# A change to a kernel

A Trainium2 kernel in Tile for eight cores. Each change is traced through the code before it is run; then its result is given, and at the end why.

## The inputs

From the reference program:

~~~python
kernel_name = 'mk_adj_seq_d1_adj_r2_a7f8b7'
~~~

The reference program's inputs, by name, type and shape, before any split over the cores:

~~~text
x: bfloat16 [8, 1024, 256]
adj: bfloat16 [8, 1024, 1024]
L0_gnn_Wq: bfloat16 [256, 256]
L0_gnn_bq: bfloat16 [256]
L0_gnn_Wk: bfloat16 [256, 256]
L0_gnn_bk: bfloat16 [256]
L0_gnn_Wv: bfloat16 [256, 256]
L0_gnn_bv: bfloat16 [256]
L0_gnn_Wo: bfloat16 [256, 256]
L0_gnn_bo: bfloat16 [256]
L0_gnn_gamma: bfloat16 [256]
L0_gnn_beta: bfloat16 [256]
~~~

## The kernel

This version passes the check below.

~~~python
import math
import concourse.bass as bass
from concourse import mybir
from concourse.libnrt import ArmIdentity, PhysicalAddress, get_dma_mask_from_physical
from concourse.masks import make_identity
BF = mybir.dt.bfloat16
F32 = mybir.dt.float32
AF = mybir.ActivationFunctionType
OP = mybir.AluOpType
N, D, H, DK = 1024, 256, 8, 32
NT = N // 128
CH = [(0, 2), (2, 2), (4, 2), (6, 1), (7, 1)]
SCALE = 1.0 / math.sqrt(DK)
LOGICAL = [ArmIdentity(k, n=128).logical for k in range(128)]
def input_shard_spec():
    b = ("core_a", "core_b", "hbm")
    return {"x": (b, None, None), "adj": (b, None, None)}
def kernel(tc, ins, outs):
    nc = tc.nc
    x, adj, out = ins["x"][:, :, :], ins["adj"][:, :, :], outs[0][:, :, :]
    W = {k: ins["L0_gnn_W" + k][:, :] for k in "qkvo"}
    B = {k: ins["L0_gnn_b" + k][:] for k in "qkvo"}
    with (
        tc.tile_pool(name="const", bufs=1) as cp,
        tc.tile_pool(name="work", bufs=8) as wp,
        tc.tile_pool(name="small", bufs=4) as sp,
        tc.tile_pool(name="ps_s", bufs=3, space=bass.MemoryType.PSUM) as ps_s,
        tc.tile_pool(name="ps_o", bufs=1, space=bass.MemoryType.PSUM) as ps_o,
        tc.tile_pool(name="ps_m", bufs=1, space=bass.MemoryType.PSUM) as ps_m,
    ):
        ident = cp.tile([128, 128], BF, name="ident")
        make_identity(nc, ident[:])
        xr = x[0].rearrange("(p t) d -> p t d", t=NT)
        ar = adj[0].rearrange("(p t) k -> p t k", t=NT)
        xs = [cp.tile([128, 2, D], BF, name=f"xs{i}") for i in range(4)]
        wn = {k: cp.tile([128, 2, D], BF, name=f"wn_{k}") for k in "qkvo"}
        adjn = [cp.tile([128, nt, N], BF, name=f"adjn{c}") for c, (_, nt) in enumerate(CH)]
        bqk = cp.tile([4, 128], BF, name="bqk")
        bv2 = cp.tile([2, 128], BF, name="bv2")
        bo = cp.tile([1, D], BF, name="bo")
        gb = cp.tile([128, 2, D], BF, name="gb")
        def load_x(eng, i):
            eng.dma_start(xs[i][:], xr[:, 2 * i : 2 * i + 2, :])
        def load_w(eng, k):
            eng.dma_start(wn[k][:], W[k].rearrange("(a p) d -> p a d", p=128))
        def load_adj(eng, c):
            t0, nt = CH[c]
            eng.dma_start(adjn[c][:], ar[:, t0 : t0 + nt, :])
        load_x(nc.sync, 0)
        nc.scalar.dma_start(wn["k"][:, 0, :], W["k"][0:128, :])
        nc.sync.dma_start(wn["q"][:, 0, :], W["q"][0:128, :])
        nc.scalar.dma_start(bqk[0:2, :], B["q"].rearrange("(g p) -> g p", p=128))
        nc.scalar.dma_start(bqk[2:4, :], B["k"].rearrange("(g p) -> g p", p=128))
        load_x(nc.sync, 1)
        load_x(nc.sync, 2)
        load_x(nc.sync, 3)
        load_w(nc.sync, "v")
        load_adj(nc.sync, 0)
        nc.sync.dma_start(wn["k"][:, 1, :], W["k"][128:256, :])
        nc.sync.dma_start(wn["q"][:, 1, :], W["q"][128:256, :])
        load_adj(nc.sync, 1)
        load_w(nc.sync, "o")
        nc.sync.dma_start(bv2[:], B["v"].rearrange("(g p) -> g p", p=128))
        nc.sync.dma_start(bo[:], B["o"].unsqueeze(0))
        nc.sync.dma_start(gb[:, 0, :], ins["L0_gnn_gamma"][:].unsqueeze(0).to_broadcast([128, D]))
        nc.sync.dma_start(gb[:, 1, :], ins["L0_gnn_beta"][:].unsqueeze(0).to_broadcast([128, D]))
        for c in range(2, len(CH)):
            load_adj(nc.sync, c)
        one = cp.tile([128, 128], BF, name="one")
        nc.vector.memset(one[:], 1.0)
        mhalf = cp.tile([128, 2], F32, name="mhalf")
        nc.vector.memset(mhalf[:], -0.5)
        warm = sp.tile([128, 1], F32, name="warm")
        nc.scalar.activation(warm[:], mhalf[:, 0:1], AF.Exp)
        wT = {k: cp.tile([128, 2, D], BF, name=f"wT_{k}") for k in "qkvo"}
        xT = cp.tile([128, 2, N], BF, name="xT")
        qT = cp.tile([128, 2, N], BF, name="qT")
        kT = cp.tile([128, 2, N], BF, name="kT")
        v_sb = cp.tile([128, NT, H, DK + 1], BF, name="v_sb")
        nc.vector.memset(v_sb[:, :, :, DK : DK + 1], 1.0)
        adjT = [cp.tile([128, NT, nt, 128], BF, name=f"adjT{c}") for c, (_, nt) in enumerate(CH)]
        bT = cp.tile([128, 4], F32, name="bT")
        bvT = cp.tile([128, 2], BF, name="bvT")
        brow = cp.tile([1, D], BF, name="brow")
        onat = [cp.tile([128, nt, 2, 128], BF, name=f"onat{c}") for c, (_, nt) in enumerate(CH)]
        oT = [cp.tile([128, 2, nt * 128], BF, name=f"oT{c}") for c, (_, nt) in enumerate(CH)]
        ysb = [cp.tile([128, nt, D], BF, name=f"ysb{c}") for c, (_, nt) in enumerate(CH)]
        recv = [cp.tile([128, 8, nt * D], BF, name=f"recv{c}") for c, (_, nt) in enumerate(CH)]
        outv = out.rearrange("r (p t) d -> p r t d", t=NT)
        S_, V_ = nc.scalar, nc.vector
        LAST = len(CH) - 1
        fins = {}
        def ps(pool, shape, dt):
            if pool == "s":
                return ps_s.tile(shape, dt, name="s_ps", tag="s")
            if pool == "o":
                return ps_o.tile(shape, dt, name="o_ps", tag="o")
            return ps_m.tile(shape, dt, name="m_ps", tag="m")
        def evict(eng, dst, src, bias=None):
            if eng is nc.scalar:
                if bias is None:
                    nc.scalar.copy(dst, src)
                else:
                    nc.scalar.activation(dst, src, AF.Identity, bias=bias)
            elif bias is None:
                nc.vector.tensor_copy(dst, src)
            else:
                nc.vector.tensor_scalar(dst, src, bias, None, op0=OP.add)
        def w_mm(pt, k, gs):
            for a in range(2):
                for n, g in enumerate(gs):
                    nc.tensor.transpose(
                        pt[:, a, n * 128 : (n + 1) * 128], wn[k][:, g, a * 128 : (a + 1) * 128], ident[:]
                    )
        def x_mm(pt, i):
            for a in range(2):
                for j in range(2):
                    nc.tensor.transpose(
                        pt[:, a, j * 128 : (j + 1) * 128], xs[i][:, j, a * 128 : (a + 1) * 128], ident[:]
                    )
        def proj_mm(pp, k, g, i):
            for a in range(2):
                nc.tensor.matmul(
                    pp, wT[k][:, a, g * 128 : (g + 1) * 128], xT[:, a, i * 256 : (i + 1) * 256], start=(a == 0), stop=(a == 1)
                )
        def w_step(k, pool="m"):
            pt = ps(pool, [128, 2, 256], BF)
            w_mm(pt, k, [0, 1])
            return lambda: evict(V_, wT[k][:], pt[:])
        def wkq1_step():
            pt = ps("m", [128, 2, 2, 128], BF)
            w_mm(pt[:, 0], "k", [1])
            w_mm(pt[:, 1], "q", [1])
            def ev():
                evict(V_, wT["k"][:, :, 128:256], pt[:, 0])
                evict(V_, wT["q"][:, :, 128:256], pt[:, 1])
            return ev
        def p_step(k, g, pairs, pool="m", eng=V_):
            pp = ps(pool, [128, len(pairs) * 256], F32)
            for n, i in enumerate(pairs):
                proj_mm(pp[:, n * 256 : (n + 1) * 256], k, g, i)
            dst = (kT if k == "k" else qT)[:, g, pairs[0] * 256 : (pairs[-1] + 1) * 256]
            col = (2 if k == "k" else 0) + g
            return lambda: evict(eng, dst, pp[:], bias=bT[:, col : col + 1])
        def v_step(i, pool="m"):
            pp = ps(pool, [128, 2, D], F32)
            for j in range(2):
                for a in range(2):
                    nc.tensor.matmul(
                        pp[:, j, :], xT[:, a, (2 * i + j) * 128 : (2 * i + j + 1) * 128], wT["v"][:, a, :],
                        start=(a == 0), stop=(a == 1),
                    )
            return lambda: evict(
                V_, v_sb[:, 2 * i : 2 * i + 2, :, 0:DK], pp[:].rearrange("p t (h d) -> p t h d", h=H)
            )
        def brow_step():
            pt = ps("m", [128, 2], BF)
            nc.tensor.transpose(pt[:], bv2[:], ident[0:2, 0:2])
            nc.vector.tensor_copy(bvT[:], pt[:])
            pb = ps("m", [1, D], F32)
            for a in range(2):
                nc.tensor.matmul(pb[:], bvT[:, a : a + 1], wT["o"][:, a, :], start=(a == 0), stop=False)
            nc.tensor.matmul(pb[:], one[0:1, 0:1], bo[:], start=False, stop=True)
            return lambda: evict(V_, brow[:], pb[:])
        def adj_step(c, hf, pool="m"):
            nt = CH[c][1]
            nj = 8 // nt
            pt = ps(pool, [128, nj, nt, 128], BF)
            src = adjn[c][:].rearrange("p t (k j) -> p t j k", j=NT)
            for j in range(nj):
                for t in range(nt):
                    nc.tensor.transpose(pt[:, j, t, :], src[:, t, hf * nj + j, :], ident[:])
            return lambda: nc.vector.tensor_scalar(
                adjT[c][:, hf * nj : hf * nj + nj, :, :], pt[:], 1e-8, None, op0=OP.max
            )
        def o_step(c, gs, pool="m"):
            nt = CH[c][1]
            pt = ps(pool, [128, len(gs), nt, 128], BF)
            for n, g in enumerate(gs):
                for t in range(nt):
                    nc.tensor.transpose(pt[:, n, t, :], onat[c][:, t, g, :], ident[:])
            return lambda: evict(
                V_, oT[c][:, gs[0] : gs[-1] + 1, :], pt[:].rearrange("p g t q -> p g (t q)")
            )
        pys = {}
        def y_res(c, pool="m"):
            t0, nt = CH[c]
            py = pys[c] = ps(pool, [128, nt, D], F32)
            for t in range(nt):
                tt = t0 + t
                nc.tensor.matmul(py[:, t, :], ident[:], xs[tt // 2][:, tt % 2, :], start=(t == 0), stop=False,
                                 skip_group_check=True)
                nc.tensor.matmul(py[:, t, :], one[0:1, 0:128], brow[:], start=False, stop=False, skip_group_check=True)
        def y_proj(c, gs):
            nt = CH[c][1]
            for t in range(nt):
                for g in gs:
                    nc.tensor.matmul(
                        pys[c][:, t, :], oT[c][:, g, t * 128 : (t + 1) * 128], wT["o"][:, g, :],
                        start=False, stop=(g == 1), skip_group_check=True,
                    )
        lns, pows = {}, {}
        def ln_a(c):
            nt = CH[c][1]
            st = sp.tile([128, nt, 6], F32, name="st")
            lns[c] = st
            for t in range(nt):
                nc.vector.bn_stats(st[:, t, :], pys[c][:, t, :])
        def ln_b(c):
            nt = CH[c][1]
            py, st = pys[c], lns[c]
            mv = sp.tile([128, nt, 2], F32, name="mv")
            rs = sp.tile([128, nt], F32, name="rs")
            z = sp.tile([128, nt, D], F32, name="z")
            for t in range(nt):
                nc.vector.bn_aggr(mv[:, t, :], st[:, t, :])
            nc.vector.tensor_scalar(rs[:], mv[:, :, 1], 1e-5, None, op0=OP.add)
            pows[c] = lambda: nc.gpsimd.tensor_tensor(rs[:], rs[:], mhalf[:, 0:nt], op=OP.pow)
            for t in range(nt):
                nc.vector.scalar_tensor_tensor(
                    z[:, t, :], py[:, t, :], mv[:, t, 0:1], gb[:, 0, :], op0=OP.subtract, op1=OP.mult
                )
            def fin():
                for t in range(nt):
                    nc.vector.scalar_tensor_tensor(
                        ysb[c][:, t, :], z[:, t, :], rs[:, t : t + 1], gb[:, 1, :], op0=OP.mult, op1=OP.add
                    )
            fins[c] = fin
        with tc.collective(
            replica_groups=[list(range(8))], shared_outs=[r[:] for r in recv], sems=len(CH)
        ) as cc:
            def exchange(c):
                t0, nt = CH[c]
                for arm in tc.SwitchCoreId([mybir.EngineType.Pool, mybir.EngineType.SP], n=128):
                    me = arm.logical % 8
                    base = int(arm) // 8 * 8
                    zero = next(PhysicalAddress.from_phys(k) for k in range(base, base + 8) if LOGICAL[k] % 8 == 0)
                    if me:
                        cc.remote_dma(
                            recv[c][:, me, :],
                            ysb[c][:].rearrange("p t d -> p (t d)"),
                            remote_sem=cc.sems[c],
                            pid=zero.pnc,
                            routing_id=zero.rid,
                            dma_engine_mask=get_dma_mask_from_physical(arm.pa.phys, zero.phys),
                        )
                    else:
                        total = sum(
                            bin(get_dma_mask_from_physical(k, zero.phys)).count("1")
                            for k in range(base, base + 8)
                            if k != zero.phys
                        )
                        if c == 0:
                            cc.wait_entry_barrier(synchronizes=[recv[0][:]])
                        cc.wait_inc(cc.sems[c], total, acquire=[recv[c][:]])
                        nc.sync.dma_start(outv[:, 0, t0 : t0 + nt, :], ysb[c][:])
                        nc.sync.dma_start(
                            outv[:, 1:8, t0 : t0 + nt, :],
                            recv[c][:, 1:8, :].rearrange("p r (t d) -> p r t d", t=nt),
                        )
            bats = []
            for c, (t0, nt) in enumerate(CH):
                for g in range(2):
                    nb = 2 * nt
                    bats += [(c, g, i, nb) for i in range(nb)]
            n = len(bats)
            sps, pes, pms, ops = {}, {}, {}, {}
            fill = [None]
            def score(b):
                c, g, i, nb = bats[b]
                t0, nt = CH[c]
                nk = NT // nb
                s = [ps("s", [128, 2, nk, nt * 128], F32) for _ in range(2)]
                for k2 in range(nk):
                    kt = i * nk + k2
                    for h in range(4):
                        r = h * DK
                        nc.tensor.matmul(
                            s[h // 2][:, h % 2, k2, :],
                            kT[r : r + DK, g, kt * 128 : (kt + 1) * 128],
                            qT[r : r + DK, g, t0 * 128 : (t0 + nt) * 128],
                            start=True,
                            stop=True,
                        )
                sps[b] = s
            def soft(b):
                pes[b] = wp.tile([128, 4, 512], BF, name="pe")
                s = sps.pop(b)
                for lo, hi in [(0, 2), (2, 4)] if b < n - 1 else [(0, 2), (2, 3), (3, 4)]:
                    pr = lo // 2
                    nc.scalar.activation(
                        pes[b][:, lo:hi, :],
                        s[pr][:, lo - 2 * pr : hi - 2 * pr].rearrange("p h k q -> p h (k q)"),
                        AF.Exp,
                        scale=SCALE,
                    )
            def mask(b, eng, lo, hi):
                c, g, i, nb = bats[b]
                nt = CH[c][1]
                nk = NT // nb
                if b not in pms:
                    pms[b] = wp.tile([128, 4, nk, nt * 128], BF, name="pm")
                eng.tensor_tensor(
                    pms[b][:, lo:hi].rearrange("p h k q -> p h (k q)"),
                    pes[b][:, lo:hi, :],
                    adjT[c][:, i * nk : (i + 1) * nk, :, :]
                    .rearrange("p k t q -> p (k t q)")
                    .unsqueeze(1)
                    .to_broadcast([128, hi - lo, 512]),
                    op=OP.mult,
                )
            def pv(b):
                c, g, i, nb = bats[b]
                nt = CH[c][1]
                nk = NT // nb
                if i == 0:
                    full = ps("o", [128, 512], F32)
                    ops[c, g] = full[:, 0 : nt * 4 * (DK + 1)].rearrange("p (t h d) -> p t h d", t=nt, h=4)
                    fill[0] = full
                o, pm = ops[c, g], pms[b]
                for h in range(4):
                    for k2 in range(nk):
                        kt = i * nk + k2
                        for t in range(nt):
                            nc.tensor.matmul(
                                o[:, t, h, :],
                                pm[:, h, k2, t * 128 : (t + 1) * 128],
                                v_sb[:, kt, g * 4 + h, :],
                                start=(i == 0 and k2 == 0 and h == 0 and t == 0),
                                stop=(i == nb - 1 and k2 == nk - 1 and h == 3 and t == nt - 1),
                                skip_group_check=True,
                            )
                if 3 < b < n - 2:
                    for _ in range(0):
                        nc.tensor.matmul(
                            fill[0][:, 384:512], ident[:], ident[:], start=False, stop=False, skip_group_check=True
                        )
            def norm(b):
                c, g, i, nb = bats[b]
                nt = CH[c][1]
                if i == nb - 1:
                    o = ops[c, g]
                    rc = sp.tile([128, nt, 4, 1], F32, name="rc")
                    nc.vector.reciprocal(rc[:], o[:, :, :, DK : DK + 1])
                    nc.vector.tensor_tensor(
                        onat[c][:, :, g, :].rearrange("p t (h d) -> p t h d", h=4),
                        o[:, :, :, 0:DK],
                        rc[:].to_broadcast([128, nt, 4, DK]),
                        op=OP.mult,
                    )
            ET = mybir.EngineType
            with tc.manual_schedule(engines={ET.PE, ET.DVE, ET.Activation, ET.Pool}):
                wu = ps("m", [128, 512], F32)
                for _ in range(16):
                    nc.tensor.matmul(wu[:, 0:128], one[:], one[:], start=True, stop=True)
                wk0 = ps("s", [128, 2, 128], BF)
                w_mm(wk0, "k", [0])
                evict(V_, wT["k"][:, :, 0:128], wk0[:])
                x0 = ps("s", [128, 2, 256], BF)
                x_mm(x0, 0)
                evict(S_, xT[:, :, 0:256], x0[:])
                wq0 = ps("s", [128, 2, 128], BF)
                w_mm(wq0, "q", [0])
                evict(V_, wT["q"][:, :, 0:128], wq0[:])
                x1 = ps("o", [128, 2, 256], BF)
                x_mm(x1, 1)
                bp = ps("m", [128, 4], BF)
                nc.tensor.transpose(bp[:], bqk[:], ident[0:4, 0:4])
                nc.vector.tensor_copy(bT[:], bp[:])
                kp = ps("s", [128, 256], F32)
                proj_mm(kp[:], "k", 0, 0)
                qp = ps("s", [128, 256], F32)
                proj_mm(qp[:], "q", 0, 0)
                evict(V_, kT[:, 0, 0:256], kp[:], bias=bT[:, 2:3])
                evict(S_, qT[:, 0, 0:256], qp[:], bias=bT[:, 0:1])
                evict(V_, xT[:, :, 256:512], x1[:])
                x2 = ps("s", [128, 2, 2, 512], BF)
                x_mm(x2[:, 0, :, 0:256], 2)
                x_mm(x2[:, 0, :, 256:512], 3)
                evict(V_, xT[:, :, 512:1024], x2[:, 0, :, 0:512])
                score(0)
                p_step("k", 0, [1])()
                w_mm(x2[:, 1, :, 0:256], "v", [0, 1])
                evict(V_, wT["v"][:], x2[:, 1, :, 0:256])
                A, C = {}, {}
                A[0] = [lambda: p_step("k", 0, [2, 3], "o")]
                C[0] = [lambda: adj_step(0, 0)]
                A[1] = [lambda: v_step(0, "o"), wkq1_step]
                C[1] = [lambda: adj_step(0, 1, "o")]
                A[2] = [lambda: p_step("k", 1, [0, 1]), lambda: p_step("q", 1, [0, 1], "o", S_)]
                C[2] = [lambda: v_step(1)]
                A[3] = [lambda: p_step("k", 1, [2, 3])]
                C[3] = [lambda: v_step(2, "o")]
                A[4] = [lambda: p_step("q", 0, [1])]
                C[4] = [lambda: v_step(3, "o")]
                A[5] = [lambda: adj_step(1, 0)]
                A[6] = [lambda: adj_step(1, 1)]
                A[7] = [lambda: w_step("o")]
                C[7] = [brow_step]
                A[8] = [lambda: p_step("q", 0, [2, 3])]
                C[8] = [lambda: p_step("q", 1, [2, 3])]
                PV = {5: [0, 1], 6: [2, 3], 7: [4, 5]}
                nxt = 6
                for w in range(8, n + 2):
                    PV[w] = []
                    while nxt <= w - 2 and nxt < n and len(PV[w]) < 2:
                        PV[w].append(nxt)
                        nxt += 1
                def put(d, w, f):
                    d.setdefault(w, []).append(f)
                D1, D2, X = {}, {}, {}
                def step2(w, f):
                    put(C, w, lambda: put(D1, w + 1, f()))
                f = 0
                for c, (t0, nt) in enumerate(CH):
                    nb = 2 * nt
                    if c > 1:
                        w = f - (4 if c == LAST else 2)
                        for hf in range(nt):
                            step2(w + hf, lambda c=c, hf=hf: adj_step(c, hf))
                    e = f + 2 * nb + 1
                    if c < LAST:
                        step2(e + 1, lambda c=c: o_step(c, [0, 1]))
                    if c < LAST - 1:
                        put(C, e + 2, lambda c=c: y_res(c))
                        put(C, e + 3, lambda c=c: y_proj(c, [0, 1]))
                        put(D1, e + 4, lambda c=c: ln_a(c))
                        put(D2, e + 4, lambda c=c: ln_b(c))
                        put(X, e + 4, lambda c=c: pows[c]())
                        put(D2, e + 5, lambda c=c: fins[c]())
                        put(X, e + 5, lambda c=c: exchange(c))
                    f += 2 * nb
                p, l = LAST - 1, LAST
                def dmask(b):
                    if b < n - 1:
                        mask(b, nc.vector, 2 if pool2(b) else 1, 4)
                    else:
                        mask(b, nc.vector, 1, 2)
                        mask(b, nc.vector, 2, 3)
                        mask(b, nc.vector, 3, 4)
                def pool2(b):
                    return b < 5 or b < n - 2 and (b % 2 == 0 or b > n - 6)
                for w in range(n):
                    soft(w)
                    if w + 1 < n:
                        score(w + 1)
                    evs = [fn() for fn in A.get(w, [])]
                    for fn in D1.get(w, []):
                        fn()
                    if evs:
                        evs.pop(0)()
                    if w:
                        dmask(w - 1)
                    for e in evs:
                        e()
                    pvs = PV.get(w, [])
                    for b in pvs[:1]:
                        pv(b)
                        norm(b)
                    for fn in D2.get(w, []):
                        fn()
                    for fn in C.get(w, []):
                        e = fn()
                        if e:
                            e()
                    for b in pvs[1:]:
                        pv(b)
                        norm(b)
                    mask(w, nc.gpsimd, 0, 2 if pool2(w) else 1)
                    for fn in X.get(w, []):
                        fn()
                y_res(p, "s")
                y_res(l)
                y_proj(p, [0, 1])
                pv(n - 2)
                dmask(n - 1)
                o_step(l, [0], "s")()
                ln_a(p)
                pv(n - 1)
                y_proj(l, [0])
                ln_b(p)
                pows[p]()
                norm(n - 1)
                o_step(l, [1], "s")()
                y_proj(l, [1])
                fins[p]()
                exchange(p)
                ln_a(l)
                ln_b(l)
                pows[l]()
                fins[l]()
                exchange(l)
~~~

## The check

Each version is built for the chip and then run in the instruction-level simulator with its race detector on. The run must end, and the outputs must be finite and agree with the reference within bounds. A version can fail by a data race, a semaphore race, a deadlock, NaN or inf, wrong values, a read of memory that it has not written, or a refusal by the build. The simulator fills memory that was never written with NaN and refuses most reads of bytes that still belong to an earlier tile. Tile gives a tile its slot at its first write; tiles of one tag take their slots in the order in which the code first writes them, while other ready work may be reordered; a deadlock over slots is found when the kernel is built. The race detector takes semaphore waits and drains, with what follows from them, as order. Queue order serves between TensorE's matmuls and transposes, except in the row-tile case below; on another engine it does not order a compute instruction's write after an earlier compute instruction's read, whatever the distance. It also counts as data races, when nothing orders them, two engines on one PSUM bank and 32-partition quadrant, reads included; two matmuls from different row tiles of one tiling mode into one bank and quadrant; and two Pool instructions in which different Q7 cores both read or both write the same 16 partitions, the cores being counted from each operand's start partition. A wait on an engine's compute instruction covers its earlier compute instructions. Most reads of SBUF or PSUM bytes last written under another tensor's name are refused, padding included.

## Change 1, to the kernel above

~~~diff
--- before.py
+++ after.py
@@ -11,6 +11,7 @@
 NT = N // 128
 CH = [(0, 2), (2, 2), (4, 2), (6, 1), (7, 1)]
 SCALE = 1.0 / math.sqrt(DK)
+SAFE, SHIFT = 30.0, 37.0
 LOGICAL = [ArmIdentity(k, n=128).logical for k in range(128)]
 def input_shard_spec():
     b = ("core_a", "core_b", "hbm")
@@ -34,7 +35,7 @@
         ar = adj[0].rearrange("(p t) k -> p t k", t=NT)
         xs = [cp.tile([128, 2, D], BF, name=f"xs{i}") for i in range(4)]
         wn = {k: cp.tile([128, 2, D], BF, name=f"wn_{k}") for k in "qkvo"}
-        adjn = [cp.tile([128, nt, N], BF, name=f"adjn{c}") for c, (_, nt) in enumerate(CH)]
+        adjn = cp.tile([128, NT, N], BF, name="adjn")
         bqk = cp.tile([4, 128], BF, name="bqk")
         bv2 = cp.tile([2, 128], BF, name="bv2")
         bo = cp.tile([1, D], BF, name="bo")
@@ -45,7 +46,7 @@
             eng.dma_start(wn[k][:], W[k].rearrange("(a p) d -> p a d", p=128))
         def load_adj(eng, c):
             t0, nt = CH[c]
-            eng.dma_start(adjn[c][:], ar[:, t0 : t0 + nt, :])
+            eng.dma_start(adjn[:, t0 : t0 + nt, :], ar[:, t0 : t0 + nt, :])
         load_x(nc.sync, 0)
         nc.scalar.dma_start(wn["k"][:, 0, :], W["k"][0:128, :])
         nc.sync.dma_start(wn["q"][:, 0, :], W["q"][0:128, :])
@@ -70,6 +71,12 @@
         nc.vector.memset(one[:], 1.0)
         mhalf = cp.tile([128, 2], F32, name="mhalf")
         nc.vector.memset(mhalf[:], -0.5)
+        shift = cp.tile([128, 1], F32, name="shift")
+        nc.vector.memset(shift[:], -SHIFT)
+        heads = cp.tile([128, 4], BF, name="heads")
+        nc.vector.memset(heads[:], 0.0)
+        for h in range(4):
+            nc.vector.memset(heads[h * DK : (h + 1) * DK, h : h + 1], 1.0)
         warm = sp.tile([128, 1], F32, name="warm")
         nc.scalar.activation(warm[:], mhalf[:, 0:1], AF.Exp)
         wT = {k: cp.tile([128, 2, D], BF, name=f"wT_{k}") for k in "qkvo"}
@@ -82,11 +89,16 @@
         bT = cp.tile([128, 4], F32, name="bT")
         bvT = cp.tile([128, 2], BF, name="bvT")
         brow = cp.tile([1, D], BF, name="brow")
-        onat = [cp.tile([128, nt, 2, 128], BF, name=f"onat{c}") for c, (_, nt) in enumerate(CH)]
+        onat = [cp.tile([128, 2, nt, 2, 128], BF, name=f"onat{c}") for c, (_, nt) in enumerate(CH)]
         oT = [cp.tile([128, 2, nt * 128], BF, name=f"oT{c}") for c, (_, nt) in enumerate(CH)]
+        sq = cp.tile([128, 2, N], BF, name="sq")
+        mx = cp.tile([128, 2], BF, name="mx")
+        safe = cp.tile([1, 1], mybir.dt.int32, name="safe")
         ysb = [cp.tile([128, nt, D], BF, name=f"ysb{c}") for c, (_, nt) in enumerate(CH)]
         recv = [cp.tile([128, 8, nt * D], BF, name=f"recv{c}") for c, (_, nt) in enumerate(CH)]
         outv = out.rearrange("r (p t) d -> p r t d", t=NT)
+        ET = mybir.EngineType
+        ENGS = [ET.PE, ET.DVE, ET.Activation, ET.Pool, ET.SP]
         S_, V_ = nc.scalar, nc.vector
         LAST = len(CH) - 1
         fins = {}
@@ -166,7 +178,8 @@
             nt = CH[c][1]
             nj = 8 // nt
             pt = ps(pool, [128, nj, nt, 128], BF)
-            src = adjn[c][:].rearrange("p t (k j) -> p t j k", j=NT)
+            t0 = CH[c][0]
+            src = adjn[:, t0 : t0 + nt, :].rearrange("p t (k j) -> p t j k", j=NT)
             for j in range(nj):
                 for t in range(nt):
                     nc.tensor.transpose(pt[:, j, t, :], src[:, t, hf * nj + j, :], ident[:])
@@ -178,10 +191,91 @@
             pt = ps(pool, [128, len(gs), nt, 128], BF)
             for n, g in enumerate(gs):
                 for t in range(nt):
-                    nc.tensor.transpose(pt[:, n, t, :], onat[c][:, t, g, :], ident[:])
+                    nc.tensor.transpose(pt[:, n, t, :], onat[c][:, bass.ds(ok[0], 1), t, g, :].squeeze(1), ident[:])
             return lambda: evict(
                 V_, oT[c][:, gs[0] : gs[-1] + 1, :], pt[:].rearrange("p g t q -> p g (t q)")
             )
+        ok = [None]
+        def sq_step(k):
+            src = qT if k == "q" else kT
+            nc.vector.tensor_tensor(sq[:], src[:], src[:], op=OP.mult)
+        def norm_step(k):
+            pn = ps("m", [128, 2, NT, 4], F32)
+            for g in range(2):
+                for t in range(NT):
+                    nc.tensor.matmul(
+                        pn[:, g, t, :], sq[:, g, t * 128 : (t + 1) * 128], heads[:], start=True, stop=True
+                    )
+            j = "qk".index(k)
+            return lambda: nc.vector.tensor_reduce(
+                mx[:, j : j + 1], pn[:].rearrange("p g t h -> p (g t h)"), axis=mybir.AxisListType.X, op=OP.max
+            )
+        def flag_step():
+            pf = ps("m", [1, 2, 128], F32)
+            for j in range(2):
+                nc.tensor.matmul(pf[:, j, :], mx[:, j : j + 1], ident[:], start=True, stop=True)
+            def ev():
+                m2 = sp.tile([1, 2], F32, name="m2")
+                nc.vector.tensor_reduce(m2[:], pf[:], axis=mybir.AxisListType.X, op=OP.max)
+                pr = sp.tile([1, 1], F32, name="pr")
+                nc.vector.tensor_tensor(pr[:], m2[:, 0:1], m2[:, 1:2], op=OP.mult)
+                nc.vector.tensor_scalar(safe[:], pr[:], (SAFE / SCALE) ** 2, None, op0=OP.is_le)
+            return ev
+        def guarded():
+            ok[0] = nc.values_load(safe[0:1, 0:1], engines=ENGS, min_val=0, max_val=1,
+                                   skip_runtime_bounds_check_because="is_le gives 0 or 1")
+            with tc.If(ok[0] == 0):
+                true_max()
+        def true_max():
+            la = cp.tile([128, N], F32, name="la")
+            lg = cp.tile([128, N], F32, name="lg")
+            qc = cp.tile([128, 2, 128], BF, name="qc")
+            pq = cp.tile([128, NT, 128], BF, name="pq")
+            pqT = cp.tile([128, NT, 128], BF, name="pqT")
+            st = cp.tile([128, 4], F32, name="sm")
+            res = cp.tile([128, NT, D], BF, name="res")
+            with tc.For_i(0, NT, 1) as t:
+                nc.vector.tensor_scalar(
+                    la[:].rearrange("p (j k) -> p j k", j=NT),
+                    adjn[:, bass.ds(t, 1), :].squeeze(1).rearrange("p (k j) -> p j k", j=NT),
+                    1e-8, None, op0=OP.max,
+                )
+                nc.scalar.activation(la[:], la[:], AF.Ln)
+                nc.vector.tensor_copy(qc[:], qT[:, :, bass.ds(t * 128, 128)])
+                for h in range(H):
+                    g, r = h // 4, h % 4 * DK
+                    for hf in range(2):
+                        sc = ps("m", [128, 512], F32)
+                        nc.tensor.matmul(
+                            sc[:], qc[r : r + DK, g, :],
+                            kT[r : r + DK, g, hf * 512 : (hf + 1) * 512], start=True, stop=True,
+                        )
+                        nc.vector.scalar_tensor_tensor(
+                            lg[:, hf * 512 : (hf + 1) * 512], sc[:], SCALE, la[:, hf * 512 : (hf + 1) * 512],
+                            op0=OP.mult, op1=OP.add,
+                        )
+                    nc.vector.tensor_reduce(st[:, 0:1], lg[:], axis=mybir.AxisListType.X, op=OP.max)
+                    nc.vector.tensor_scalar(st[:, 1:2], st[:, 0:1], -1.0, None, op0=OP.mult)
+                    nc.scalar.activation(
+                        pq[:].rearrange("p j k -> p (j k)"), lg[:], AF.Exp, bias=st[:, 1:2], accum_out=st[:, 2:3]
+                    )
+                    nc.vector.reciprocal(st[:, 3:4], st[:, 2:3])
+                    pt = ps("m", [128, NT, 128], BF)
+                    for j in range(NT):
+                        nc.tensor.transpose(pt[:, j, :], pq[:, j, :], ident[:])
+                    nc.vector.tensor_copy(pqT[:], pt[:])
+                    po = ps("m", [128, DK], F32)
+                    for j in range(NT):
+                        nc.tensor.matmul(
+                            po[:], pqT[:, j, :], v_sb[:, j, h, 0:DK], start=(j == 0), stop=(j == NT - 1)
+                        )
+                    nc.vector.tensor_scalar(
+                        res[:, bass.ds(t, 1), h * DK : (h + 1) * DK].squeeze(1), po[:], st[:, 3:4], None, op0=OP.mult
+                    )
+            for c, (t0, nt) in enumerate(CH):
+                nc.vector.tensor_copy(
+                    onat[c][:, 0].rearrange("p t g d -> p t (g d)"), res[:, t0 : t0 + nt, :]
+                )
         pys = {}
         def y_res(c, pool="m"):
             t0, nt = CH[c]
@@ -292,6 +386,7 @@
                         pes[b][:, lo:hi, :],
                         s[pr][:, lo - 2 * pr : hi - 2 * pr].rearrange("p h k q -> p h (k q)"),
                         AF.Exp,
+                        bias=shift[:],
                         scale=SCALE,
                     )
             def mask(b, eng, lo, hi):
@@ -343,12 +438,11 @@
                     rc = sp.tile([128, nt, 4, 1], F32, name="rc")
                     nc.vector.reciprocal(rc[:], o[:, :, :, DK : DK + 1])
                     nc.vector.tensor_tensor(
-                        onat[c][:, :, g, :].rearrange("p t (h d) -> p t h d", h=4),
+                        onat[c][:, 1, :, g, :].rearrange("p t (h d) -> p t h d", h=4),
                         o[:, :, :, 0:DK],
                         rc[:].to_broadcast([128, nt, 4, DK]),
                         op=OP.mult,
                     )
-            ET = mybir.EngineType
             with tc.manual_schedule(engines={ET.PE, ET.DVE, ET.Activation, ET.Pool}):
                 wu = ps("m", [128, 512], F32)
                 for _ in range(16):
@@ -411,14 +505,21 @@
                 D1, D2, X = {}, {}, {}
                 def step2(w, f):
                     put(C, w, lambda: put(D1, w + 1, f()))
+                put(D2, 4, lambda: sq_step("k"))
+                step2(6, lambda: norm_step("k"))
+                put(D2, 9, lambda: sq_step("q"))
+                step2(9, lambda: norm_step("q"))
+                step2(10, flag_step)
                 f = 0
                 for c, (t0, nt) in enumerate(CH):
                     nb = 2 * nt
                     if c > 1:
-                        w = f - (4 if c == LAST else 2)
+                        w = f - (5 if c == 2 else 4 if c == LAST else 2)
                         for hf in range(nt):
                             step2(w + hf, lambda c=c, hf=hf: adj_step(c, hf))
                     e = f + 2 * nb + 1
+                    if c == 0:
+                        e = 12
                     if c < LAST:
                         step2(e + 1, lambda c=c: o_step(c, [0, 1]))
                     if c < LAST - 1:
@@ -459,6 +560,8 @@
                         norm(b)
                     for fn in D2.get(w, []):
                         fn()
+                    if w == 12:
+                        guarded()
                     for fn in C.get(w, []):
                         e = fn()
                         if e:
~~~

### Trace

1. Hunks in order.
- Constants `SAFE, SHIFT = 30.0, 37.0`.
- `adjn` becomes one tile [128, 8, 1024] BF, and loads and `adj_step` slice it by `t0`.
- New `shift`, `heads`.
- `onat[c]` gains a dimension of 2. New `sq`, `mx`, `safe`. `ET` moves up, and `ENGS` names five engines.
- `o_step` reads `onat[c][:, bass.ds(ok[0], 1), t, g, :]`.
- New `sq_step`, `norm_step`, `flag_step`, `guarded`, `true_max`, all using PSUM tag "m" (one bank, one slot).
- `soft` takes `bias=shift[:]`. `norm` writes index 1 of `onat`.
- Schedule: new entries at w = 4, 6, 9, 9, 10. Adjacency of chunk 2 moves to w = 11, 12. Chunk 0 gets `e = 12`. `guarded()` runs at w = 12, before `C`.

2. Adjacency. Chunks write `adjn[:, 0:2]`, `[2:4]`, `[4:6]`, `[6:7]`, `[7:8]`, which cover all 8 rows of NT. `adj_step(2, hf)` reads rows 4:6, written by `load_adj(nc.sync, 2)`. With nt = 2, nj = 4, so hf = 0, 1 covers j = 0..7. The ranges are disjoint and every row has a writer under the same name.

3. New constants. `heads` is zeroed over 128 partitions, then 32-row pieces start at partitions 0, 32, 64 and 96. Each column h has ones on head h's 32 rows. Starts are legal, and Tile tracks the write after write. `shift` is fp32 [128,1], written before the first `soft`, and is a legal per-partition bias.

4. SBUF space, since growth is real. Bytes per partition, const pool:
- ident 256, xs 4096, wn 4096, adjn 16384, bqk and bv2 512, bo 512, gb 1024, one 256: 27136.
- wT, xT, qT, kT at 4096 each: 43520. v_sb 8·8·33·2 = 4224: 47744. adjT 16384: 64128. brow 512: 64640.
- onat 8192: 72832. oT 4096, sq 4096, ysb 4096: 85120. recv 32768: 117888.
- la, lg 8192; qc 512; pq, pqT 4096; res 4096: 134784. Eight tiny tiles at 32 each: 135040.

Work: pe and pm, 4096 each, eight slots: 65536, giving 200576. Small: z 2048, st 64, and six tags at 32 (warm, mv, rs, rc, m2, pr): 2304 × 4 = 9216, giving 209792. The Trainium skill gives 224 − 16, about 208 KiB usable. It fits with about 3,000 bytes left, which is tight but inside.

5. PSUM space. "s" tiles are 4096 bytes, so 3 × 2 = 6 banks; "o" 1; "m" 1. New "m" shapes: pn 256 bytes, pf 1024, sc 2048, pt 8·128·2 = 2048, po 128. All fit one bank.

6. Are q and k complete when squared? For k: g = 0 is written by the prologue (columns 0:256 and 256:512) and by `A[0]`; g = 1 by `A[2]` and `A[3]`. Those evictions are emitted by w = 3, before `D2[4]`. For q: g = 0 by the prologue, `A[4]` and `A[8]`; g = 1 by `A[2]` and `C[8]`. The second `sq_step` is at w = 9. The bytes all have writers first. The overwrite of `sq` at w = 9 follows PE reads from w = 6; Tile tracks that WAR across engines.

7. Does the single "m" slot deadlock? First trip: `C[6]` writes pn after `A[6]`'s eviction. At w = 7, `evs = [fn() for fn in A.get(w, [])]` emits `w_step("o")`'s transposes before `D1[7]` emits the reduce of pn. PE must then wait on a DVE reduce that is later in code. That reduce needs only pn matmuls already ahead on PE, and on DVE it precedes the `w_step` eviction. Nothing on DVE in front of it depends on those transposes. PE waits, DVE proceeds, no cycle.

8. Middle trips. w = 9: pn(q) in C, reduced in `D1[10]`. w = 10: pf in C after that reduce, so `mx` has both columns; read in `D1[11]`. w = 11: adj(2,0) in C, evicted in `D1[12]`. w = 12: slot is free when `guarded()` begins; afterwards adj(2,1), evicted in `D1[13]`. `C[13]` o_step(0), evicted in `D1[14]`. `C[14]` y_res(0) holds "m" to `D2[16]` (`ln_b`). Nothing else is scheduled on "m" from 14 to 16, because chunk 2 moved from 14, 15 to 11, 12. Chunk 1: e = 17, o at 18, y 19 to 21; chunk 3 adjacency at 22; chunk 4 at 24. The last trips are unaltered. The slot chain closes.

9. The branch. `safe` is written in `D1[11]`; `values_load` at w = 12 reads it on all five engines. `true_max` contains a `For_i`, whose barrier needs all engines; ENGS has five. Live across the branch are score(13)'s "s" tiles and an "o" accumulation; `true_max` uses only "m" and new tiles, so it takes neither slot. Every instruction needed before the branch is already emitted, so no engine waits at the branch for work behind it. How the scheduler treats a branch in a manually ordered region is left open here; the printed lines show no cycle.

10. `ok[0]` is None until w = 12; could `o_step` run earlier? The earliest is e + 1 = 13 with the `c == 0` override; without it, it would have been 10. Closed. With safe = 1, index 1 is read, which `norm` wrote under the same name; index 0 is then never touched. With safe = 0, index 0 is filled for every chunk by the copy loop.

11. Numerics. The bound: |q|²·|k|² ≤ (30/SCALE)², so scaled scores stay within ±30. exp(s − 37) ranges from e^-67 to e^-7; times 1e-8 it is about 1e-37 at worst, still above the bf16 normal minimum of about 1.2e-38. The common factor cancels in `rc`. For typical scores near zero, e^-37 is 8.5e-17, and the reciprocal is about 1e16 or less, finite. For unsafe data the fast half could overflow near score 125; the input draws are not shown, but ordinary projections give norm-square products well below 28800.

12. Operand legality. `norm_step`: lhsT [128,128], rhs [128,4], out [128,4]; each has start and stop, so bits cleared by a neighbour in the same bank cost no partial sum. `flag_step`: mx column [128,1] against ident gives [1,128]. The reduce to bf16 `mx` uses max, which accumulates no rounding. is_le into int32 gives 0 or 1. `scalar_tensor_tensor` has one PSUM input. GpSimd gets no PSUM operand. In `true_max`, sc from different row tiles share one slot, but each is read by DVE before the next is written.

13. Bank conflicts. PE writes to "m" and DVE reads of it are separated by tile dependencies; "s" and "o" keep their own banks. Nothing new shares a bank unsynchronised.

14. Weighing. No certain fault was found. The riskiest new access is the register-indexed PE read of `onat`, closed by `if c == 0: e = 12` with `guarded()` at w = 12 and by `onat[c][:, 1, :, g, :]` in `norm`. Residual doubt lies in the branch inside the manual schedule and in the tight space. The forecast is that it will pass.

Verdict before the run: it passes the check (chance of passing: 70 in 100).

### Result

The version passed the check.

## Why change 1 passed

A near version deadlocked:

~~~text
concourse.bass_interp.DeadlockException: Deadlock detected!
Tile m_ps_1244 (needed by I-1245, InstMatmult from kernel.py::185) is waiting for a slot of tag 'm' of pool 'ps_m' (bufs=1); all of that tag's slots are held by m_ps_1239.
If the tiles on a line above must be live at the same time, raise bufs= for their tag or give some of them another tag.
Core 0, ins I-1246, InstMatmult from kernel.py::185 deadlocked waiting for instruction I-1245, InstMatmult from kernel.py::185 to start in instruction I-1246
Core 0, ins I-1247, InstMatmult from kernel.py::185 deadlocked waiting for instruction I-1246, InstMatmult from kernel.py::185 to start in instruction I-1247
[cut]
~~~

From that version to this one:

~~~diff
--- before.py
+++ after.py
@@ -509,16 +509,16 @@
                 step2(6, lambda: norm_step("k"))
                 put(D2, 9, lambda: sq_step("q"))
-                step2(10, lambda: norm_step("q"))
-                step2(11, flag_step)
+                step2(9, lambda: norm_step("q"))
+                step2(10, flag_step)
                 f = 0
                 for c, (t0, nt) in enumerate(CH):
                     nb = 2 * nt
                     if c > 1:
-                        w = f - (4 if c == LAST else 2)
+                        w = f - (5 if c == 2 else 4 if c == LAST else 2)
                         for hf in range(nt):
                             step2(w + hf, lambda c=c, hf=hf: adj_step(c, hf))
                     e = f + 2 * nb + 1
                     if c == 0:
-                        e = 13
+                        e = 12
                     if c < LAST:
                         step2(e + 1, lambda c=c: o_step(c, [0, 1]))
@@ -543,6 +543,4 @@
                     return b < 5 or b < n - 2 and (b % 2 == 0 or b > n - 6)
                 for w in range(n):
-                    if w == 13:
-                        guarded()
                     soft(w)
                     if w + 1 < n:
@@ -563,4 +561,6 @@
                     for fn in D2.get(w, []):
                         fn()
+                    if w == 12:
+                        guarded()
                     for fn in C.get(w, []):
                         e = fn()
~~~

The single slot of tag "m" (`bufs=1`) is the place most easily broken. `y_res(c)` takes it and keeps it until `ln_b(c)` has read `pys[c]`, so no other "m" tile may be written on PE in between, ahead of `y_proj`.

In the near version, `e = 13` put `y_res(0)` in `C[15]`, `y_proj` in `C[16]` and `ln_b` in `D2[17]`. For chunk 2, f = 16, so `w = f - 2` put `adj_step(2, 1)` also in `C[15]`, appended after `y_res(0)`. Its transposes wait for the slot; the slot waits for `y_proj`, which stands behind them in the manually ordered PE stream. The message fits: kernel.py::185 counts out to the transpose in `adj_step`, and m_ps_1239 is the tile of `y_res(0)`, whose four matmuls fill the gap before m_ps_1244. The four transposes of `o_step(0)` ahead of `adj_step(2, 0)` in `C[14]` would leave the same gap, but their eviction in `D1[15]` needs nothing behind the waiting transposes, so that wait ends.

Here `w = f - (5 if c == 2 else ...)` puts the adjacency in `C[11]` and `C[12]`, evicted in `D1[12]` and `D1[13]`. With `e = 12`, `o_step` follows in `C[13]` and `y_res(0)` in `C[14]`; "m" has no other user until `D2[16]`. Moving `norm_step("q")` and `flag_step` to 9 and 10 vacates 11.

Before the change e was 9, so the tile was released in `D2[13]`, before the adjacency at 14. The deciding rule is that of the manual schedule: on a manually ordered engine, a write that waits for a tag's only slot holds up everything written after it, so nothing that leads to the slot's release may stand behind it.

On a chip. No chip run of this version is shown, and a pass in the simulator leaves that open.

The trace in hindsight. The forecast was right. Step 8 decided it: it traced "m" through w = 9 to 16 and named why nothing collides, "chunk 2 moved from 14, 15 to 11, 12". Recounted: f = 16 gives 11 and 12, and `y_res(0)` at 14 is released in `D2[16]`. The space sum of step 4 also recounts to 209792 bytes, about 3,000 below the limit of about 208 KiB.

No step that bears on the outcome proved false. Step 1 is wrong in a detail: it says that all five new functions use PSUM tag "m", but `sq_step` takes no PSUM tile, and `guarded` uses the tag only through `true_max`.

Step 9 left builder behaviour for a branch in a manual schedule open; the pass settles that it builds and ends. Step 11 rested on input draws that are not printed. The pass settles the values on the test's inputs only; whether `true_max` was taken is not shown.

To carry over. When a step schedule is shifted around a one-slot PSUM tag on a manually ordered engine, list each tile's first write and last read by step. Check that no other tile of that tag is first written between a held tile's opening matmul and the later matmuls that lead to its release.
